# A change to a kernel

A Trainium2 kernel in raw Bass. Each change is traced through the code before it is run; then its result is given, and at the end why.

## The inputs

From the reference program:

~~~python
kernel_name = 'mk_conv_seq_d2_conv_nchw512_54bc01'
~~~

The reference program's inputs, by name, type and shape:

~~~text
x: float32 [8, 512, 32, 32]
L0_conv_norm_w: float32 [512]
L0_conv_norm_b: float32 [512]
L0_conv_qkv_w: float32 [1536, 512]
L0_conv_qkv_b: float32 [1536]
L0_conv_proj_w: float32 [512, 512]
L0_conv_proj_b: float32 [512]
L1_conv_norm_w: float32 [512]
L1_conv_norm_b: float32 [512]
L1_conv_proj_w: float32 [1536, 512]
L1_conv_proj_b: float32 [1536]
L1_conv_out_w: float32 [512, 512]
L1_conv_out_b: float32 [512]
~~~

## The kernel

This version passes the check below. Parts that the changes do not touch are left out, as marked.

~~~python
from contextlib import ExitStack
import numpy as np
import concourse.bass as bass
from concourse import mybir
F32 = mybir.dt.float32
F32R = mybir.dt.float32r
I32 = mybir.dt.int32
ALU = mybir.AluOpType
ACT = mybir.ActivationFunctionType
AX = mybir.AxisListType
P = 128
B = 8
LAYERS = 2
C = 512
T = 1024
H = 8
D = C // H
KT = C // P
HALF = 512
NT = T // P
TILES = H * NT
PASSES = LAYERS * B
GROUP = 2 * P
GROUPS = TILES // 2
BLK = T // P
PAIRS = H // 2
PT_STEPS = 2 * NT
NORM_GROUPS = 32
EPS = 1e-5
SCALE = 1.0 / np.sqrt(D)
RSQRT_SEED = 0x5F3759DF
LO_CREDIT, SUM_CREDIT, SPLIT_CREDIT, OUT_CREDIT, PV_CREDIT, STORE_CREDIT = 2, 1, 4, 8, 1, 1
CHAIN = 20
LATER_QK_N = [3] * 12 + [2, 2, 2, 6]
LATER_QK = [sum(LATER_QK_N[m // 4 * 4:m]) for m in range(PT_STEPS)]
def build(nc, x, wqk, wv, wp, bqk, bv, bo, nw, nb, consts, out):
    mid = nc.dram_tensor("layer0_out", (B, C, T), F32, kind="Internal").ap()
    with ExitStack() as ctx:
        base = [(nc.sbuf_base + 63) // 64 * 64]
        def sb(name, shape, dt, at=None):
            size = int(np.prod(shape[1:])) * 4
            where = base[0] if at is None else at
            t = nc.alloc_sbuf_tensor_at(name, shape, dt, offset=where)
            if at is None:
                base[0] += (size + 31) // 32 * 32
            return t
        def sem(name):
            return ctx.enter_context(nc.semaphore(name))
        def f32(ap):
            return ap.bitcast(F32)
        wp_hi = sb("wp_hi", [P, KT, C], F32R)
        wp_at = base[0]
        wp_lo = sb("wp_lo", [P, KT, C], F32R)
        wp_raw = sb("wp_raw", [P, KT, C], F32, at=wp_at)
        pt_hi = sb("pt_hi", [P, 2, BLK, GROUP], F32R)
        pt_lo = sb("pt_lo", [P, 2, BLK, GROUP], F32R)
        wv_raw = [sb(f"wv_raw{s}", [P, C], F32) for s in range(2)]
        wqk_hi = [sb(f"wqk_hi{s}", [P, KT, P], F32R) for s in range(2)]
        wqk_at = [base[0] + s * KT * P * 4 for s in range(2)]
        wqk_lo = [sb(f"wqk_lo{s}", [P, KT, P], F32R) for s in range(2)]
        wqk_raw = [sb(f"wqk_raw{s}", [P, KT, P], F32, at=wqk_at[s]) for s in range(2)]
        xn_hi = sb("xn_hi", [P, KT, T], F32R)
        x_at = base[0]
        xn_lo = sb("xn_lo", [P, KT, T], F32R)
        x_raw = sb("x_raw", [P, KT, T], F32, at=x_at)
        qk = sb("qk", [P, T], F32)
        q_st = [sb(f"q_st{s}", [P, T], F32R) for s in range(2)]
        kh_st = [sb(f"kh_st{s}", [P, T], F32R) for s in range(2)]
        kl_st = [sb(f"kl_st{s}", [P, T], F32R) for s in range(2)]
        q2_st = [sb(f"q2_st{s}", [P, T], F32R) for s in range(2)]
        v_raw = sb("v_raw", [P, BLK, C], F32)
        v_st = [sb(f"v_st{s}", [P, BLK, 2 * D], F32R) for s in range(2)]
        attn = sb("attn", [P, T], F32)
        o_part = [sb(f"o_part{s}", [P, GROUP], F32) for s in range(2)]
        a_hi = sb("a_hi", [P, PAIRS, T], F32R)
        a_lo = sb("a_lo", [P, PAIRS, T], F32R)
        probs = [sb(f"probs{s}", [P, T], F32) for s in range(2)]
        stage = probs + [sb(f"stage{s}", [P, T], F32) for s in range(2)]
        const_sb = sb("const_sb", [P, 2 * P], F32)
        ident, group_mean = const_sb[:, 0:P], const_sb[:, P:2 * P]
        bqk_sb = sb("bqk_sb", [P, LAYERS * H], F32)
        bqk_sc = sb("bqk_sc", [P, LAYERS * H], F32)
        bo_sb = sb("bo_sb", [P, LAYERS * KT], F32)
        bv_sb = sb("bv_sb", [P, LAYERS * KT], F32)
        nw_sb = sb("nw_sb", [P, LAYERS * KT], F32)
        nb_sb = sb("nb_sb", [P, LAYERS * KT], F32)
        row_stats = sb("row_stats", [P, 16], F32)
        qk_scale = row_stats[:, 12:13]
        row_min, row_sum, row_rcp = (row_stats[:, 4 * n:4 * n + 4] for n in range(3))
        bn_part = sb("bn_part", [P, KT, 12], F32)
        bn = sb("bn", [P, KT, 2], F32)
        gmean = sb("gmean", [P, KT], F32)
        work = sb("work", [P, KT], F32)
        spread = sb("spread", [P, KT], F32)
        var_eps = sb("var_eps", [P, KT], F32)
        neg_half = sb("neg_half", [P, KT], F32)
        seed = sb("seed", [P, KT], I32)
        rstd_bits = sb("rstd_bits", [P, KT], I32)
        rstd = rstd_bits[:, :].bitcast(F32)
        norm_a = sb("norm_a", [P, KT], F32)
        norm_b = sb("norm_b", [P, KT], F32)
        scratch = sb("scratch", [P, 8], F32)
        assert base[0] <= nc.sbuf_usable_end, (base[0], nc.sbuf_usable_end)
        wv_hi = pt_hi[:, :, :, :].rearrange("p a b c -> p (a b c)")[:, 0:KT * C].rearrange("p (k n) -> p k n", k=KT)
        wv_lo = pt_lo[:, :, :, :].rearrange("p a b c -> p (a b c)")[:, 0:KT * C].rearrange("p (k n) -> p k n", k=KT)
        ps_s = ctx.enter_context(nc.psum_tensor("ps_s", [P, 2, T], F32))
        ps_t = ctx.enter_context(nc.psum_tensor("ps_t", [P, 2, HALF], F32))
        ps_o = ctx.enter_context(nc.psum_tensor("ps_o", [P, HALF], F32))
        ps_g = ctx.enter_context(nc.psum_tensor("ps_g", [P, HALF], F32))
        s_bank = [ps_s[:, n // 2, (n % 2) * HALF:(n % 2 + 1) * HALF] for n in range(4)]
        t_bank = [ps_t[:, n, :] for n in range(2)]
        o_bank, g_bank = ps_o[:, :], ps_g[:, :]
        stat_bank = t_bank[1]
        out_bank = s_bank + t_bank + [g_bank, o_bank]
        qk_bank = {0: s_bank[0:2], 1: s_bank[2:4]}
        v_bank = 2 * (t_bank + [g_bank, o_bank])
        const_loaded = sem("const_loaded")
        x_loaded = [sem(f"x_loaded{c}") for c in range(KT)]
        wqk_loaded = [sem(f"wqk_loaded{s}") for s in range(2)]
        wp_loaded = sem("wp_loaded")
        wv_loaded = [sem(f"wv_loaded{s}") for s in range(2)]
        q_moved = sem("q_moved")
        stacked = [sem(f"stacked{s}") for s in range(2)]
        res_loaded = sem("res_loaded")
        res_loaded_p = sem("res_loaded_p")
        out_stored = sem("out_stored")
# ... lines 127 to 141 left out
        v_hi_done = sem("v_hi_done")
        v_ready = sem("v_ready")
        scores_ready = sem("scores_ready")
        min_ready = sem("min_ready")
# ... lines 146 to 150 left out
        lo_ready = sem("lo_ready")
        pv_done = sem("pv_done")
        part_ready = sem("part_ready")
        attn_ready = sem("attn_ready")
# ... lines 155 to 163 left out
        waits_passed = sem("waits_passed")
        def within(value, low, high):
            return value.with_bounds(min_val=low, max_val=high)
        def next_pass(i):
            return within(i + 1 - (i + 1) // PASSES, 0, PASSES - 1)
        def lo_at(n, half):
            return 2 * n + half + 1 + LO_CREDIT
        def sum_at(g):
            return g + 1 + SUM_CREDIT
        def a_at(pair, k):
            return 4 * pair + k + 1 + SPLIT_CREDIT
        def pv_at(g):
            return g + 1 + PV_CREDIT
        def stored_before(i):
            return 64 * i + STORE_CREDIT
        def out_at(i, q):
            return 8 * i + q + 1 + OUT_CREDIT
        def wait_alone(eng, semaphore, value):
            eng.wait_ge(semaphore, value)
            eng.sem_inc(waits_passed, 1)
        block = ctx.enter_context(nc.Block())
        @block.sync
        def _(sp):
            def load_x(source, image):
                for c in range(KT):
                    sp.dma_start(x_raw[:, c, :], source[image, c * P:(c + 1) * P, :]).then_inc(x_loaded[c], 16)
            def load_wqk(row, s):
                sp.dma_start(wqk_raw[s][:, :, :], wqk[row, :, :, :]).then_inc(wqk_loaded[s], 16)
            def load_wv(layer, k):
                sp.dma_start(wv_raw[k % 2][:, :], wv[layer, k, :, :]).then_inc(wv_loaded[k % 2], 16)
            def load_wp(layer):
                sp.dma_start(wp_raw[:, :, :], wp[layer, :, :, :].rearrange("k p n -> p k n")).then_inc(wp_loaded, 16)
            def stack(hd, s):
                sp.wait_ge(qk_split, 2 * hd + 2)
                sp.dma_start(f32(q_st[s][0:D, :]), f32(kh_st[s][0:D, :])).then_inc(q_moved, 16)
                sp.dma_start(f32(q_st[s][D:P, :]), f32(kl_st[s][0:D, :])).then_inc(q_moved, 16)
                sp.dma_start(f32(q2_st[s][D:P, :]), f32(kh_st[s][0:D, :])).then_inc(q_moved, 16)
                sp.wait_ge(q_moved, 48 * (hd + 1))
                sp.dma_start(f32(kh_st[s][0:D, :]), f32(kh_st[s][D:P, :])).then_inc(stacked[s], 16)
                sp.dma_start(f32(kl_st[s][0:D, 0:HALF]), f32(kl_st[s][D:P, 0:HALF])).then_inc(stacked[s], 16)
            def load_res(i, o, done):
                with sp.If(i < B):
                    sp.dma_start(stage[o][:, :], x[within(i, 0, B - 1), o * P:(o + 1) * P, :]).then_inc(done, 16)
                with sp.Else():
                    sp.dma_start(stage[o][:, :], mid[within(i - B, 0, B - 1), o * P:(o + 1) * P, :]).then_inc(done, 16)
            load_x(x, 0)
            sp.dma_start(const_sb[:, :], consts).then_inc(const_loaded, 16)
            sp.dma_start(bqk_sb[:, :], bqk).then_inc(const_loaded, 16)
            sp.dma_start(bo_sb[:, :], bo).then_inc(const_loaded, 16)
            sp.dma_start(nw_sb[:, :], nw).then_inc(const_loaded, 16)
            sp.dma_start(nb_sb[:, :], nb).then_inc(const_loaded, 16)
            sp.dma_start(bv_sb[:, :], bv).then_inc(const_loaded, 16)
# ... lines 216 to 222 left out
            with sp.Fori(0, PASSES) as i:
# ... lines 224 to 229 left out
                stack(hd0, 0)
                with sp.Fori(0, PAIRS - 1) as p:
                    for e in range(2):
                        hh = 2 * p + e
                        wait_alone(sp, qk_acc, 2 * (hd0 + hh + 2))
                        if e == 0:
                            load_wqk(within(layer * H + hh + 3, 0, LAYERS * H - 1), 1)
                        else:
                            with sp.If(p < PAIRS - 2):
                                load_wqk(within(layer * H + hh + 3, 0, LAYERS * H - 1), 0)
# ... lines 240 to 252 left out
                for k in range(2):
                    sp.wait_ge(wv_ready, KT * i + k + 3)
                    load_wv(next_layer, k)
                wait_alone(sp, transposed, 2 * TILES * (i + 1))
                load_res(i, 0, res_loaded_p)
                load_res(i, 1, res_loaded_p)
# ... lines 259 to 272 left out
        def _(pool):
            def split_wqk(hd, s, pair):
                wait_alone(pool, wqk_loaded[s], 16 * (pair + 1))
                nc.gpsimd.tensor_scalar(wqk_hi[s][:, :, :], wqk_raw[s][:, :, :], 1.0, 1.0, ALU.mult, ALU.mult).then_inc(wqk_hi_done, 1)
                pool.wait_ge(wqk_hi_done, hd + 1)
                nc.gpsimd.tensor_tensor(wqk_lo[s][:, :, :], wqk_raw[s][:, :, :], f32(wqk_hi[s][:, :, :]),
                                        ALU.subtract).then_inc(wqk_ready, 1)
            def split_wv(seq, k):
                wait_alone(pool, wv_loaded[k % 2], 16 * (2 * seq + k // 2 + 1))
                nc.gpsimd.tensor_scalar(wv_hi[:, k, :], wv_raw[k % 2][:, :], 1.0, 1.0, ALU.mult, ALU.mult).then_inc(wv_hi_done, 1)
                pool.wait_ge(wv_hi_done, KT * seq + k + 1)
                nc.gpsimd.tensor_tensor(wv_lo[:, k, :], wv_raw[k % 2][:, :], f32(wv_hi[:, k, :]),
                                        ALU.subtract).then_inc(wv_ready, 1)
            def split_wp(layer, k):
                wait_alone(pool, wp_loaded, 16 * (layer + 1))
                nc.gpsimd.tensor_scalar(wp_hi[:, k, :], wp_raw[:, k, :], 1.0, 1.0, ALU.mult, ALU.mult).then_inc(wp_hi_done, 1)
                pool.wait_ge(wp_hi_done, KT * layer + k + 1)
                nc.gpsimd.tensor_tensor(wp_lo[:, k, :], wp_raw[:, k, :], f32(wp_hi[:, k, :]),
                                        ALU.subtract).then_inc(wp_ready, 1)
            def split_qk(hd, s, half):
                cols = slice(half * HALF, (half + 1) * HALF)
                wait_alone(pool, qk_evac, 2 * hd + half + 1)
                nc.gpsimd.tensor_scalar(kh_st[s][:, cols], qk[:, cols], 1.0, 1.0, ALU.mult, ALU.mult).then_inc(qk_hi_done, 1)
                pool.wait_ge(qk_hi_done, 2 * hd + half + 1)
                nc.gpsimd.tensor_tensor(kl_st[s][:, cols], qk[:, cols], f32(kh_st[s][:, cols]),
                                        ALU.subtract).then_inc(qk_split, 1)
            def v_low(hd, hh, s):
                pool.wait_ge(v_hi_done, hd + 1)
                nc.gpsimd.tensor_tensor(v_st[s][:, :, D:2 * D], v_raw[:, :, bass.ds(hh * D, D)],
                                        f32(v_st[s][:, :, 0:D]), ALU.subtract).then_inc(v_ready, 1)
            def normalise(n, m):
                wait_alone(pool, rcp_ready, n + 1)
                nc.gpsimd.tensor_scalar(probs[m % 2][:, :], probs[m % 2][:, :], row_rcp[:, m % 4:m % 4 + 1], 1.0,
                                        ALU.mult, ALU.mult).then_inc(probs_ready, 1)
            def x_normalise(seq, c):
                if c == 0:
                    wait_alone(pool, chain, CHAIN * (seq + 1))
                nc.gpsimd.tensor_scalar(x_raw[:, c, :], x_raw[:, c, :], norm_a[:, c:c + 1], norm_b[:, c:c + 1],
                                        ALU.mult, ALU.add).then_inc(xn_f32, 1)
            nc.gpsimd.memset(scratch[:, 4:6], 0.0).then_inc(a_ready, SPLIT_CREDIT)
            nc.gpsimd.memset(scratch[:, 6:8], 0.0).then_inc(out_stored, STORE_CREDIT)
            split_wqk(0, 0, 0)
            for c in range(KT):
# ... lines 316 to 319 left out
            def attn_split(pair, p, k):
                cols = slice(k * GROUP, (k + 1) * GROUP)
                src = attn[:, cols].rearrange("p (o t) -> p o t", o=1)
                hi, lo = a_hi[:, bass.ds(p, 1), cols], a_lo[:, bass.ds(p, 1), cols]
                pool.wait_ge(attn_ready, sum_at(8 * pair + 4 + k))
                pool.wait_ge(a_hi_done, 4 * pair + k + 1)
                nc.gpsimd.tensor_tensor(lo, src, f32(hi), ALU.subtract).then_inc(a_ready, 1)
            def pair_steps(i, p, last):
                pair = PAIRS * i + p
                tile = TILES * i + PT_STEPS * p
                for e in range(2):
                    hh = 2 * p + e
                    hd = H * i + hh
                    for j in range(NT):
                        m = NT * e + j
                        if j == 1 and not (last and e == 1):
                            split_qk(hd + 1, 1 - e, 1)
                        if j == 3 and not (last and e == 1):
                            v_low(hd + 1, hh + 1, 1 - e)
                        if e == 1 and j in (5, 7):
                            attn_split(pair, p, (j - 5) // 2)
                        if j == 4 + e and not (last and e == 1):
                            split_wqk(hd + 3, 1 - e, pair + 1 + e)
                        if j == 6 and not last:
                            pool.wait_ge(scores_ready, tile + NT * (e + 1))
                            split_qk(hd + 2, e, 0)
                        if not (last and m + 2 >= PT_STEPS):
                            normalise(tile + m + 2, m + 2)
                attn_split(pair, p, 2)
                if last:
                    pool.wait_ge(pv_done, pv_at(8 * pair + 7))
                    split_wv(i + 1, 0)
                attn_split(pair, p, 3)
                if last:
                    split_wv(i + 1, 1)
                    for c in range(KT):
                        x_normalise(i + 1, c)
                    for k in range(2, KT):
                        split_wv(i + 1, k)
            with pool.Fori(0, PASSES) as i:
# ... lines 360 to 366 left out
                split_qk(hd0 + 1, 1, 0)
                normalise(TILES * i, 0)
                normalise(TILES * i + 1, 1)
                v_low(hd0, 0, 0)
                with pool.Fori(0, PAIRS - 1) as p:
                    pair_steps(i, p, False)
                pair_steps(i, PAIRS - 1, True)
        @block.scalar
        def _(act):
            def evac_qk(hd, col, half, bank, before):
                if before:
                    act.wait_ge(qk_split, 2 * hd + half - 1)
                wait_alone(act, qk_acc, 2 * hd + half + 1)
                nc.scalar.activation(qk[:, half * HALF:(half + 1) * HALF], bank, ACT.Identity,
                                     bias=bqk_sc[:, bass.ds(col, 1)], scale=qk_scale[:, :]).then_inc(qk_evac, 1)
            def v_high(hd, hh, s, groups):
                if groups is not None:
                    act.wait_ge(pv_done, pv_at(groups - 1))
                nc.scalar.copy(v_st[s][:, :, 0:D], v_raw[:, :, bass.ds(hh * D, D)]).then_inc(v_hi_done, 1)
            def exponential(n, m, old):
                act.wait_ge(min_ready, n + 1)
                if old is not None:
                    act.wait_ge(transposed, old)
                nc.scalar.activation(probs[m % 2][:, :], ps_s[:, m % 2, :], ACT.Exp, bias=row_min[:, m % 4:m % 4 + 1],
                                     scale=-1.0, accum_out=row_sum[:, m % 4:m % 4 + 1]).then_inc(exp_ready, 1)
            def high_part(n, m, half):
                act.wait_ge(transposed, 2 * n + half + 1)
                nc.scalar.copy(pt_hi[:, m // 2 % 2, 4 * half:4 * half + 4, (m % 2) * P:(m % 2 + 1) * P],
                               ps_t[:, half, :].rearrange("p (b t) -> p b t", b=4)).then_inc(hi_ready, 1)
            def other_half(g, k):
                src, dst = (slice(D, P), slice(0, D)) if k < 4 else (slice(0, D), slice(D, P))
                act.wait_ge(pv_done, pv_at(g))
                nc.scalar.copy(o_part[k % 2][dst, :], ps_o[src, 0:GROUP]).then_inc(part_ready, 1)
            def x_high(seq, c):
                act.wait_ge(xn_f32, KT * seq + c + 1)
                nc.scalar.copy(xn_hi[:, c, :], x_raw[:, c, :]).then_inc(xn_hi_done, 1)
            def attn_high(pair, p, k):
                cols = slice(k * GROUP, (k + 1) * GROUP)
                act.wait_ge(attn_ready, sum_at(8 * pair + 4 + k))
                nc.scalar.copy(a_hi[:, bass.ds(p, 1), cols],
                               attn[:, cols].rearrange("p (o t) -> p o t", o=1)).then_inc(a_hi_done, 1)
            for c in range(KT):
                x_high(0, c)
            act.wait_ge(setup_done, 2)
            def pair_steps(i, p, last):
                pair = PAIRS * i + p
                tile = TILES * i + PT_STEPS * p
                col = (i // B) * H
                for e in range(2):
                    hh = 2 * p + e
                    hd = H * i + hh
                    for j in range(NT):
                        m = NT * e + j
                        if not last and m >= 4 and m % 2 == 0:
                            other_half(8 * pair + m // 2 - 2, m // 2 - 2)
                        high_part(tile + m, m, 0)
                        high_part(tile + m, m, 1)
                        if m == PT_STEPS - 1 or last and m >= 3 and m % 2 == 1:
                            other_half(8 * pair + (m - 3) // 2, (m - 3) // 2)
                        if not (last and m + 2 >= PT_STEPS):
                            exponential(tile + m + 2, m + 2, 2 * (tile + m) + 2)
                        if j in (3, 7) and not last:
                            evac_qk(hd + 2, col + hh + 2, j // 4, g_bank, True)
                        if j == 2 and not (last and e == 1):
                            v_high(hd + 1, hh + 1, 1 - e, 4 * hd)
                        if e == 1 and j in (4, 6):
                            attn_high(pair, p, (j - 4) // 2)
                attn_high(pair, p, 2)
                other_half(8 * pair + 7, 7)
                attn_high(pair, p, 3)
                if last:
                    for c in range(KT):
                        x_high(i + 1, c)
            with act.Fori(0, PASSES) as i:
                hd0 = H * i
                col = (i // B) * H
                evac_qk(hd0, col, 0, qk_bank[0][0], False)
                evac_qk(hd0, col, 1, qk_bank[0][1], False)
                evac_qk(hd0 + 1, col + 1, 0, qk_bank[1][0], True)
                evac_qk(hd0 + 1, col + 1, 1, qk_bank[1][1], True)
                act.wait_ge(out_stored, stored_before(i))
                exponential(TILES * i, 0, None)
                exponential(TILES * i + 1, 1, None)
                act.wait_ge(v_evac, 8 * i + 8)
                v_high(hd0, 0, 0, None)
                with act.Fori(0, PAIRS - 1) as p:
                    pair_steps(i, p, False)
                pair_steps(i, PAIRS - 1, True)
        @block.vector
        def _(dve):
            def smallest(n, m):
                dve.wait_ge(scores_ready, n + 1)
                nc.vector.tensor_reduce(row_min[:, m % 4:m % 4 + 1], ps_s[:, m % 2, :], AX.X, ALU.min).then_inc(min_ready, 1)
            def reciprocal(n, m):
                dve.wait_ge(exp_ready, n + 1)
                nc.vector.reciprocal(row_rcp[:, m % 4:m % 4 + 1], row_sum[:, m % 4:m % 4 + 1]).then_inc(rcp_ready, 1)
            def low_part(n, m, half):
                dve.wait_ge(hi_ready, 2 * n + half + 1)
                place = (slice(None), m // 2 % 2, slice(4 * half, 4 * half + 4), slice((m % 2) * P, (m % 2 + 1) * P))
                nc.vector.tensor_tensor(pt_lo[place], ps_t[:, half, :].rearrange("p (b t) -> p b t", b=4),
                                        f32(pt_hi[place]), ALU.subtract).then_inc(lo_ready, 1)
            def add_halves(pair, lay, p, k):
                rows = slice(0, D) if k < 4 else slice(D, P)
                cols = slice((k % 4) * GROUP, (k % 4 + 1) * GROUP)
                dve.wait_ge(part_ready, 8 * pair + k + 1)
                if k < 4:
                    dve.wait_ge(a_ready, a_at(pair - 1, k))
                nc.vector.scalar_tensor_tensor(out=attn[rows, cols], in0=ps_o[rows, 0:GROUP],
                                               scalar=bv_sb[rows, bass.ds(lay * KT + p, 1)], in1=o_part[k % 2][rows, :],
                                               op0=ALU.add, op1=ALU.add).then_inc(attn_ready, 1)
            def half_stats(seq, c):
                dve.wait_ge(x_loaded[c], 16 * (seq + 1))
                nc.vector.bn_stats(bn_part[:, c, 0:6], x_raw[:, c, 0:HALF])
                nc.vector.bn_stats(bn_part[:, c, 6:12], x_raw[:, c, HALF:T]).then_inc(half_stat_ready, 1)
            def channel_stats(seq, c):
                wait_alone(dve, half_stat_ready, KT * seq + c + 1)
                nc.vector.bn_aggr(bn[:, c, :], bn_part[:, c, :]).then_inc(stat_ready, 1)
            def link(ins, seq, k):
                ins.then_inc(chain, 1)
                dve.wait_ge(chain, CHAIN * seq + k)
            def group_spread(seq):
                dve.wait_ge(stat_sum, 2 * seq + 1)
                link(nc.vector.tensor_copy(gmean[:, :], stat_bank[:, 0:KT]), seq, 1)
                link(nc.vector.tensor_tensor(work[:, :], bn[:, :, 0], gmean[:, :], ALU.subtract), seq, 2)
                link(nc.vector.tensor_tensor(work[:, :], work[:, :], work[:, :], ALU.mult), seq, 3)
                link(nc.vector.tensor_tensor(spread[:, :], work[:, :], bn[:, :, 1], ALU.add), seq, 4)
            def norm_coefs(seq, lay):
                dve.wait_ge(stat_sum, 2 * seq + 2)
                link(nc.vector.tensor_scalar(var_eps[:, :], stat_bank[:, KT:2 * KT], EPS, None, ALU.add), seq, 5)
                link(nc.vector.tensor_scalar(neg_half[:, :], var_eps[:, :], -0.5, None, ALU.mult), seq, 6)
                link(nc.vector.tensor_scalar(seed[:, :], var_eps[:, :].bitcast(I32), 1, None,
                                             ALU.logical_shift_right), seq, 7)
                link(nc.vector.tensor_scalar(rstd_bits[:, :], seed[:, :], -1.0, float(RSQRT_SEED),
# ... lines 500 to 509 left out
            def x_low(seq, c):
                dve.wait_ge(xn_hi_done, KT * seq + c + 1)
                nc.vector.tensor_tensor(xn_lo[:, c, :], x_raw[:, c, :], f32(xn_hi[:, c, :]),
                                        ALU.subtract).then_inc(xn_ready, 1)
            def evac_v(i, b):
                dve.wait_ge(v_acc, 8 * i + b + 1)
                nc.vector.tensor_copy(v_raw[:, b, :], v_bank[b]).then_inc(v_evac, 1)
            def output(i, lay, q):
                o, cols = q // 2, slice((q % 2) * HALF, (q % 2 + 1) * HALF)
                dve.wait_ge(proj_acc, 8 * i + q + 1)
                dve.wait_ge(res_loaded_p if o < 2 else res_loaded, 32 * (i + 1))
                nc.vector.scalar_tensor_tensor(out=stage[o][:, cols], in0=out_bank[q],
                                               scalar=bo_sb[:, bass.ds(lay * KT + o, 1)], in1=stage[o][:, cols],
                                               op0=ALU.add, op1=ALU.add).then_inc(out_ready, 1)
            nc.vector.memset(scratch[:, 0:1], 0.0).then_inc(lo_ready, LO_CREDIT)
            nc.vector.memset(scratch[:, 1:2], 0.0).then_inc(attn_ready, SUM_CREDIT)
            nc.vector.memset(scratch[:, 2:3], 0.0).then_inc(out_ready, OUT_CREDIT)
            nc.vector.memset(scratch[:, 3:4], 0.0).then_inc(pv_done, PV_CREDIT)
            nc.vector.memset(qk_scale[0:D, :], -SCALE)
            nc.vector.memset(qk_scale[D:P, :], 1.0).then_inc(setup_done, 1)
            for c in range(KT):
                half_stats(0, c)
# ... lines 532 to 537 left out
            dve.wait_ge(setup_done, 1)
            nc.vector.tensor_scalar(bqk_sc[:, :], bqk_sb[:, :], qk_scale[:, :], None, ALU.mult).then_inc(setup_done, 1)
            for c in range(KT):
                x_low(0, c)
            def pair_steps(i, lay, p, last):
                pair = PAIRS * i + p
                tile = TILES * i + PT_STEPS * p
                for m in range(PT_STEPS):
                    if not last and m >= 4 and m % 2 == 0:
                        add_halves(pair, lay, p, m // 2 - 2)
                    if not (last and m + 2 >= PT_STEPS):
                        smallest(tile + m + 2, m + 2)
                    low_part(tile + m, m, 0)
                    low_part(tile + m, m, 1)
                    if m == PT_STEPS - 1 or last and m >= 3 and m % 2 == 1:
                        add_halves(pair, lay, p, (m - 3) // 2)
                    if not (last and m + 2 >= PT_STEPS):
                        reciprocal(tile + m + 2, m + 2)
                    if last and m == PT_STEPS - 2:
                        half_stats(i + 1, 0)
                if last:
                    for c in range(1, KT):
                        half_stats(i + 1, c)
                        channel_stats(i + 1, c - 1)
                    channel_stats(i + 1, KT - 1)
                    group_spread(i + 1)
                add_halves(pair, lay, p, 7)
            with dve.Fori(0, PASSES) as i:
# ... lines 566 to 581 left out
                for q in range(3, 8):
                    output(i, lay, q)
        @block.tensor
        def _(pe):
            def mac(bank, stat, mov, n, first, last):
                hi_lo = ((0, 0), (0, 1), (1, 0))[n % 3]
                return nc.tensor.matmul(bank, stat[hi_lo[0]](n // 3), mov[hi_lo[1]](n // 3), start=first, stop=last)
            def qk_part(half, bank, s, lo, hi):
                stat = (lambda k: wqk_hi[s][:, k, :], lambda k: wqk_lo[s][:, k, :])
                mov = tuple((lambda k, xn=xn: xn[:, k, half * HALF:(half + 1) * HALF]) for xn in (xn_hi, xn_lo))
                for n in range(lo, hi):
                    mm = mac(bank, stat, mov, n, n == 0, n == 3 * KT - 1)
                if hi == 3 * KT:
                    mm.then_inc(qk_acc, 1)
            def values(b, lo=0, hi=3 * KT):
                stat = tuple((lambda k, xn=xn: xn[:, k, b * P:(b + 1) * P]) for xn in (xn_hi, xn_lo))
                mov = (lambda k: wv_hi[:, k, :], lambda k: wv_lo[:, k, :])
                for n in range(lo, hi):
                    mm = mac(v_bank[b], stat, mov, n, n == 0, n == 3 * KT - 1)
                if hi == 3 * KT:
                    mm.then_inc(v_acc, 1)
            def project(q, lo, hi):
                o, half = q // 2, q % 2
                stat = tuple((lambda k, w=w: w[:, k, o * P:(o + 1) * P]) for w in (wp_hi, wp_lo))
                mov = tuple((lambda k, a=a: a[:, k, half * HALF:(half + 1) * HALF]) for a in (a_hi, a_lo))
                for n in range(lo, hi):
                    mm = mac(out_bank[q], stat, mov, n, n == 0, n == 3 * KT - 1)
                if hi == 3 * KT:
                    mm.then_inc(proj_acc, 1)
            def scores(m, s):
                tile = slice((m % NT) * P, (m % NT + 1) * P)
                top, low = slice(0, D), slice(D, P)
                first, second = slice(0, HALF), slice(HALF, T)
                for cols in (first, second):
                    nc.tensor.matmul(ps_s[:, m % 2, cols], q_st[s][:, tile], kh_st[s][:, cols], start=True, stop=False)
                nc.tensor.matmul(ps_s[:, m % 2, first], q_st[s][top, tile], kl_st[s][top, first], start=False, stop=True)
                mm = nc.tensor.matmul(ps_s[:, m % 2, second], q2_st[s][low, tile], kl_st[s][low, second],
                                      start=False, stop=True)
                mm.then_inc(scores_ready, 1)
            def transpose(n, m):
                pe.wait_ge(probs_ready, n + 1)
                for half in range(2):
                    pe.wait_ge(lo_ready, lo_at(n - 1, half))
                    for b in range(4):
                        mm = nc.tensor.transpose(ps_t[:, half, b * P:(b + 1) * P],
                                                 probs[m % 2][:, (4 * half + b) * P:(4 * half + b + 1) * P], ident)
                    mm.then_inc(transposed, 1)
            def weigh(tile, g, hd, k, lo, hi):
                if lo == 0:
                    pe.wait_ge(attn_ready, sum_at(g - 1))
                    pe.wait_ge(v_ready, hd + 1)
                    pe.wait_ge(lo_ready, lo_at(tile + 2 * k + 1, 1))
                for b in range(lo, hi):
                    v = v_st[k // 4][:, b, :]
                    nc.tensor.matmul(ps_o[:, 0:GROUP], v, pt_hi[:, k % 2, b, :], start=(b == 0), stop=False)
                    mm = nc.tensor.matmul(ps_o[:, 0:GROUP], v, pt_lo[:, k % 2, b, :], start=False, stop=(b == BLK - 1))
                if hi == BLK:
                    mm.then_inc(pv_done, 1)
            def group_average(seq, what, cols):
                nc.tensor.matmul(stat_bank[:, cols], group_mean, what, start=True, stop=True).then_inc(stat_sum, 1)
            def average_means(seq):
                pe.wait_ge(stat_ready, KT * (seq + 1))
                group_average(seq, bn[:, :, 0], slice(0, KT))
            def average_spreads(seq):
                pe.wait_ge(chain, CHAIN * seq + 4)
                group_average(seq, spread[:, :], slice(KT, 2 * KT))
            pe.wait_ge(const_loaded, 16 * 6)
            average_means(0)
            average_spreads(0)
            def later_qk(i, m, hd, e, j):
                if m == 0:
                    pe.wait_ge(v_evac, 8 * i + 8)
                if j == 0:
                    pe.wait_ge(wqk_ready, hd + 3)
                if j % 4 == 0:
                    pe.wait_ge(qk_evac, 2 * (hd + 2) + j // 4)
                qk_part(j // 4, g_bank, e, LATER_QK[m], LATER_QK[m] + LATER_QK_N[m])
            def pair_steps(i, p, last):
                pair = PAIRS * i + p
                tile = TILES * i + PT_STEPS * p
                for e in range(2):
                    hh = 2 * p + e
                    hd = H * i + hh
                    for j in range(NT):
                        m = NT * e + j
                        if not (last and m + 2 >= PT_STEPS):
                            pe.wait_ge(exp_ready, tile + m + 1)
                            s = (m + 2) // NT % 2
                            if j == NT - 2:
                                pe.wait_ge(stacked[s], 32 * (4 * i + p + 1 + e))
                            scores(m + 2, s)
                        elif m == PT_STEPS - 2:
                            pe.wait_ge(exp_ready, tile + m + 1)
                            project(0, 0, 3)
                        else:
                            project(0, 3, 6)
                        transpose(tile + m, m)
                        if not last and m < PT_STEPS - 1:
                            later_qk(i, m, hd, e, j)
                        if last and m == 0:
                            pe.wait_ge(wp_ready, KT * (i // B + 1))
                            pe.wait_ge(qk_evac, 2 * H * (i + 1))
                            pe.wait_ge(a_ready, a_at(PAIRS * i + 1, 3))
                            project(6, 0, 6)
                        if last and m == 1:
                            pe.wait_ge(a_ready, a_at(PAIRS * i + 2, 3))
                            project(6, 6, 9)
                        if m >= 2:
                            k = (m - 2) // 2
                            weigh(tile, 8 * pair + k, H * i + 2 * p + k // 4, k, 4 * (m % 2), 4 * (m % 2) + 4)
                        if not last and m == PT_STEPS - 1:
                            later_qk(i, m, hd, e, j)
            with pe.Fori(0, PASSES) as i:
                hd0 = H * i
                pe.wait_ge(wqk_ready, hd0 + 1)
                for half in range(2):
                    pe.wait_ge(out_ready, out_at(i - 1, half))
                    for k in range(KT):
                        if half == 0:
                            pe.wait_ge(xn_ready, KT * i + k + 1)
                        qk_part(half, qk_bank[0][half], 0, 3 * k, 3 * k + 3)
                for b in range(4):
# ... lines 704 to 709 left out
                for half in range(2):
                    qk_part(half, qk_bank[1][half], 1, 0, 3 * KT)
                pe.wait_ge(stacked[0], 32 * (4 * i + 1))
                scores(0, 0)
                for b in (4, 5):
                    pe.wait_ge(v_evac, 8 * i + b - 3)
                    values(b)
                pe.wait_ge(qk_evac, 2 * hd0 + 4)
                scores(1, 0)
                for b in (6, 7):
                    pe.wait_ge(v_evac, 8 * i + b - 3)
                    values(b)
                wait_alone(pe, v_evac, 8 * i + 6)
                with pe.Fori(0, PAIRS - 1) as p:
                    pair_steps(i, p, False)
                    pair = PAIRS * i + p
                    weigh(TILES * i + PT_STEPS * p, 8 * pair + 7, H * i + 2 * p + 1, 7, 0, BLK)
                pair_steps(i, PAIRS - 1, True)
                pe.wait_ge(exp_ready, TILES * (i + 1))
                project(0, 6, 9)
                for q in (1, 2):
                    project(q, 0, 9)
                weigh(TILES * i + PT_STEPS * (PAIRS - 1), GROUPS * (i + 1) - 1, H * i + H - 1, 7, 0, BLK)
                wait_alone(pe, lo_ready, lo_at(TILES * (i + 1) - 1, 1))
                average_means(i + 1)
                project(3, 0, 9)
                average_spreads(i + 1)
                project(4, 0, 9)
                pe.wait_ge(a_ready, a_at(PAIRS * i + 3, 3))
                for q in range(5):
                    project(q, 9, 12)
                pe.wait_ge(chain, CHAIN * (i + 2))
                project(5, 0, 12)
                project(6, 9, 12)
                project(7, 0, 12)
def kernel(**inputs):
    import concourse.bacc as bacc
    from concourse.bass_utils import run_bass_kernel_spmd
    def both(name0, name1):
        return np.stack([np.asarray(inputs["L0_conv_" + name0]), np.asarray(inputs["L1_conv_" + name1])])
    def columns(a):
        return np.ascontiguousarray(a.reshape(-1, P).T)
    qkv = both("qkv_w", "proj_w").reshape(LAYERS, H, 3, D, C)
    qkv_b = both("qkv_b", "proj_b").reshape(LAYERS, H, 3, D)
# ... lines 754 to 773 left out
    args = [nc.dram_tensor("in_" + n, a.shape, mybir.dt.from_np(a.dtype), kind="ExternalInput").ap()
            for n, a in arrays.items()]
    out = nc.dram_tensor("out", (B, C, T), F32, kind="ExternalOutput").ap()
# ... lines 777 to 780 left out
~~~

## The check

Each version is built for the chip and then run in the instruction-level simulator with its race detector on. The run must end, and the outputs must be finite and agree with the reference within bounds. A version can fail by a data race, a semaphore race, a deadlock, NaN or inf, wrong values, a read of memory that it has not written, or a refusal by the build. The simulator fills memory that was never written with NaN and refuses most reads of bytes that still belong to an earlier tile. The race detector takes semaphore waits and drains, with what follows from them, as order. Queue order serves between TensorE's matmuls and transposes, except in the row-tile case below; on another engine it does not order a compute instruction's write after an earlier compute instruction's read, whatever the distance. It also counts as data races, when nothing orders them, two engines on one PSUM bank and 32-partition quadrant, reads included; two matmuls from different row tiles of one tiling mode into one bank and quadrant; and two Pool instructions in which different Q7 cores both read or both write the same 16 partitions, the cores being counted from each operand's start partition. A wait on an engine's compute instruction covers its earlier compute instructions. Most reads of SBUF or PSUM bytes last written under another tensor's name are refused, padding included.

## Change 1, to the kernel above

~~~diff
--- before.py
+++ after.py
@@ -67,7 +67,6 @@
         q_st = [sb(f"q_st{s}", [P, T], F32R) for s in range(2)]
         kh_st = [sb(f"kh_st{s}", [P, T], F32R) for s in range(2)]
         kl_st = [sb(f"kl_st{s}", [P, T], F32R) for s in range(2)]
-        q2_st = [sb(f"q2_st{s}", [P, T], F32R) for s in range(2)]
         v_raw = sb("v_raw", [P, BLK, C], F32)
         v_st = [sb(f"v_st{s}", [P, BLK, 2 * D], F32R) for s in range(2)]
         attn = sb("attn", [P, T], F32)
@@ -84,9 +83,10 @@
         bv_sb = sb("bv_sb", [P, LAYERS * KT], F32)
         nw_sb = sb("nw_sb", [P, LAYERS * KT], F32)
         nb_sb = sb("nb_sb", [P, LAYERS * KT], F32)
-        row_stats = sb("row_stats", [P, 16], F32)
-        qk_scale = row_stats[:, 12:13]
-        row_min, row_sum, row_rcp = (row_stats[:, 4 * n:4 * n + 4] for n in range(3))
+        qk_scale = sb("qk_scale", [P, 1], F32)
+        row_min = sb("row_min", [P, 4], F32)
+        row_sum = sb("row_sum", [P, 4], F32)
+        row_rcp = sb("row_rcp", [P, 4], F32)
         bn_part = sb("bn_part", [P, KT, 12], F32)
         bn = sb("bn", [P, KT, 2], F32)
         gmean = sb("gmean", [P, KT], F32)
@@ -197,10 +197,9 @@
                 sp.wait_ge(qk_split, 2 * hd + 2)
                 sp.dma_start(f32(q_st[s][0:D, :]), f32(kh_st[s][0:D, :])).then_inc(q_moved, 16)
                 sp.dma_start(f32(q_st[s][D:P, :]), f32(kl_st[s][0:D, :])).then_inc(q_moved, 16)
-                sp.dma_start(f32(q2_st[s][D:P, :]), f32(kh_st[s][0:D, :])).then_inc(q_moved, 16)
-                sp.wait_ge(q_moved, 48 * (hd + 1))
+                sp.wait_ge(q_moved, 32 * (hd + 1))
                 sp.dma_start(f32(kh_st[s][0:D, :]), f32(kh_st[s][D:P, :])).then_inc(stacked[s], 16)
-                sp.dma_start(f32(kl_st[s][0:D, 0:HALF]), f32(kl_st[s][D:P, 0:HALF])).then_inc(stacked[s], 16)
+                sp.dma_start(f32(kl_st[s][0:D, :]), f32(kl_st[s][D:P, :])).then_inc(stacked[s], 16)
             def load_res(i, o, done):
                 with sp.If(i < B):
                     sp.dma_start(stage[o][:, :], x[within(i, 0, B - 1), o * P:(o + 1) * P, :]).then_inc(done, 16)
@@ -609,34 +608,46 @@
                 if hi == 3 * KT:
                     mm.then_inc(proj_acc, 1)
             def scores(m, s):
-                tile = slice((m % NT) * P, (m % NT + 1) * P)
-                top, low = slice(0, D), slice(D, P)
-                first, second = slice(0, HALF), slice(HALF, T)
-                for cols in (first, second):
-                    nc.tensor.matmul(ps_s[:, m % 2, cols], q_st[s][:, tile], kh_st[s][:, cols], start=True, stop=False)
-                nc.tensor.matmul(ps_s[:, m % 2, first], q_st[s][top, tile], kl_st[s][top, first], start=False, stop=True)
-                mm = nc.tensor.matmul(ps_s[:, m % 2, second], q2_st[s][low, tile], kl_st[s][low, second],
-                                      start=False, stop=True)
+                j = m % NT
+                for half in range(2):
+                    cols = slice(half * HALF, (half + 1) * HALF)
+                    nc.tensor.matmul(ps_s[:, m % 2, cols], q_st[s][:, j * P:(j + 1) * P], kh_st[s][:, cols],
+                                     start=True, stop=False)
+                    mm = nc.tensor.matmul(ps_s[:, m % 2, cols], q_st[s][:, j * P:(j + 1) * P], kl_st[s][:, cols],
+                                          start=False, stop=True)
                 mm.then_inc(scores_ready, 1)
-            def transpose(n, m):
+            def transpose(m, c):
+                mm = nc.tensor.transpose(ps_t[:, c // 4, (c % 4) * P:(c % 4 + 1) * P],
+                                         probs[m % 2][:, c * P:(c + 1) * P], ident)
+                if c % 4 == 3:
+                    mm.then_inc(transposed, 1)
+            def weigh_high(k, b):
+                mm = nc.tensor.matmul(ps_o[:, 0:GROUP], v_st[k // 4][:, b, :], pt_hi[:, k % 2, b, :],
+                                      start=(b == 0), stop=(b == BLK - 1))
+                if b == BLK - 1:
+                    mm.then_inc(pv_done, 1)
+            def weigh_low(k, b):
+                nc.tensor.matmul(ps_o[0:D, 0:GROUP], v_st[k // 4][:, b, 0:D], pt_lo[:, k % 2, b, :],
+                                 start=False, stop=False)
+            def group_free(tile, g, hd, k):
+                pe.wait_ge(attn_ready, sum_at(g - 1))
+                pe.wait_ge(v_ready, hd + 1)
+                pe.wait_ge(lo_ready, lo_at(tile + 2 * k + 1, 1))
+            def transpose_and_weigh(n, m, k):
                 pe.wait_ge(probs_ready, n + 1)
-                for half in range(2):
-                    pe.wait_ge(lo_ready, lo_at(n - 1, half))
-                    for b in range(4):
-                        mm = nc.tensor.transpose(ps_t[:, half, b * P:(b + 1) * P],
-                                                 probs[m % 2][:, (4 * half + b) * P:(4 * half + b + 1) * P], ident)
-                    mm.then_inc(transposed, 1)
-            def weigh(tile, g, hd, k, lo, hi):
-                if lo == 0:
-                    pe.wait_ge(attn_ready, sum_at(g - 1))
-                    pe.wait_ge(v_ready, hd + 1)
-                    pe.wait_ge(lo_ready, lo_at(tile + 2 * k + 1, 1))
-                for b in range(lo, hi):
-                    v = v_st[k // 4][:, b, :]
-                    nc.tensor.matmul(ps_o[:, 0:GROUP], v, pt_hi[:, k % 2, b, :], start=(b == 0), stop=False)
-                    mm = nc.tensor.matmul(ps_o[:, 0:GROUP], v, pt_lo[:, k % 2, b, :], start=False, stop=(b == BLK - 1))
-                if hi == BLK:
-                    mm.then_inc(pv_done, 1)
+                for c in range(BLK):
+                    if c % 4 == 0:
+                        pe.wait_ge(lo_ready, lo_at(n - 1, c // 4))
+                    transpose(m, c)
+                    if k is not None and m % 2 == 1:
+                        weigh_low(k, c)
+            def last_group(tile, g, hd):
+                group_free(tile, g, hd, 7)
+                weigh_high(7, 0)
+                for b in range(BLK):
+                    weigh_low(7, b)
+                for b in range(1, BLK):
+                    weigh_high(7, b)
             def group_average(seq, what, cols):
                 nc.tensor.matmul(stat_bank[:, cols], group_mean, what, start=True, stop=True).then_inc(stat_sum, 1)
             def average_means(seq):
@@ -675,7 +686,8 @@
                             project(0, 0, 3)
                         else:
                             project(0, 3, 6)
-                        transpose(tile + m, m)
+                        k = (m - 2) // 2 if m >= 2 else None
+                        transpose_and_weigh(tile + m, m, k)
                         if not last and m < PT_STEPS - 1:
                             later_qk(i, m, hd, e, j)
                         if last and m == 0:
@@ -686,9 +698,12 @@
                         if last and m == 1:
                             pe.wait_ge(a_ready, a_at(PAIRS * i + 2, 3))
                             project(6, 6, 9)
-                        if m >= 2:
-                            k = (m - 2) // 2
-                            weigh(tile, 8 * pair + k, H * i + 2 * p + k // 4, k, 4 * (m % 2), 4 * (m % 2) + 4)
+                        if k is not None and m % 2 == 0:
+                            group_free(tile, 8 * pair + k, H * i + 2 * p + k // 4, k)
+                            for b in range(BLK - 1):
+                                weigh_high(k, b)
+                        elif k is not None:
+                            weigh_high(k, BLK - 1)
                         if not last and m == PT_STEPS - 1:
                             later_qk(i, m, hd, e, j)
             with pe.Fori(0, PASSES) as i:
@@ -723,13 +738,13 @@
                 with pe.Fori(0, PAIRS - 1) as p:
                     pair_steps(i, p, False)
                     pair = PAIRS * i + p
-                    weigh(TILES * i + PT_STEPS * p, 8 * pair + 7, H * i + 2 * p + 1, 7, 0, BLK)
+                    last_group(TILES * i + PT_STEPS * p, 8 * pair + 7, H * i + 2 * p + 1)
                 pair_steps(i, PAIRS - 1, True)
                 pe.wait_ge(exp_ready, TILES * (i + 1))
                 project(0, 6, 9)
                 for q in (1, 2):
                     project(q, 0, 9)
-                weigh(TILES * i + PT_STEPS * (PAIRS - 1), GROUPS * (i + 1) - 1, H * i + H - 1, 7, 0, BLK)
+                last_group(TILES * i + PT_STEPS * (PAIRS - 1), GROUPS * (i + 1) - 1, H * i + H - 1)
                 wait_alone(pe, lo_ready, lo_at(TILES * (i + 1) - 1, 1))
                 average_means(i + 1)
                 project(3, 0, 9)
~~~

### Trace

**Step 1. The hunks.**
- h1 removes `q2_st` (two slots of [P, T]).
- h2 replaces the single `row_stats` tensor by `qk_scale` [P,1] and `row_min`, `row_sum`, `row_rcp` [P,4].
- h3 changes `stack`: two copies on `q_moved` instead of three, the wait becomes `32 * (hd + 1)`, and the `kl_st` copy covers all T columns.
- h4 rewrites `scores`: four K=128 matmuls, with `q_st` stationary for both `kh_st` and `kl_st`, into `ps_s`.
- h5 splits `transpose`/`weigh` into `transpose`, `weigh_high`, `weigh_low`, `group_free`, `transpose_and_weigh` and `last_group`. It touches `ps_t`, `ps_o`, `pt_hi`, `pt_lo`, `v_st`, `transposed` and `pv_done`.
- h6 and h7 change `pair_steps` on the PE: lows go between the transposes at odd m, highs 0..6 come at even m, and high 7 at odd m.
- h8 uses `last_group` for k=7 in both places.

**Step 2. Names and space.** `q2_st` is used only in `stack` and `scores`, and both uses are gone. Its removal frees 8192 B per partition. The row tensors grow from 64 B to 4 × 32 = 128 B. Space shrinks, so no sum is needed. The printed users of the row tensors index `[:, m % 4:m % 4 + 1]` and `qk_scale[:, :]`, legal on [P,4] and [P,1].

**Step 3. First writes of the row tensors.** Is `qk_scale` complete before it is read? Memsets on 0:D and D:P precede `.then_inc(setup_done, 1)`; a wait on the second covers the first. DVE waits `setup_done` 1 and ACT waits 2. `row_min` is written by `smallest` and read after `min_ready`. `row_sum` comes from `accum_out` and is read after `exp_ready`. `row_rcp` is read on Pool after `rcp_ready`. Every byte has a writer under its new name.

**Step 4. Counts in `stack`.** Each head adds 32 to `q_moved`. For hd=0 the wait is 32, for hd=1 it is 64, for hd=127 it is 4096. Both copies must fully land, because the Trainium skill's page on DMA says only the full increment means landed; the wait equals the sum of all increments issued so far, so a partial count cannot meet it. The next head's copies are issued after this wait, so no foreign increments fill it. `stacked[s]` still gets 2 × 16 per head, matching `32 * (4 * i + p + 1 + e)`.

**Step 5. The wider `kl_st` copy.** It overwrites `kl_st[0:D, HALF:T]`, which held the query's low part. The reader of that part is `q_st[s][D:P, :]` <- `kl_st[s][0:D, :]`, finished by the `q_moved` wait. Source and destination partitions are disjoint. Can Pool's rewrite for head hd+2 meet this copy or the PE's reads? `split_qk(hd + 2, e, 0)` follows `pool.wait_ge(scores_ready, tile + NT * (e + 1))`. For i=0, p=0, e=0 that is 8: all of head 0's scores, each issued behind `stacked[0]`. The half-1 rewrite comes later on Pool and inherits that order. At a pass start the split of hd0 sits in left-out lines, but its inputs are evacuated after a further pass of PE work.

**Step 6. Values of the scores.** `q_st` is [q_hi; q_lo], `kh_st` [k_hi; k_hi], `kl_st` [k_lo; k_lo]. The two matmuls give q_hi·k_hi + q_lo·k_hi + q_hi·k_lo + q_lo·k_lo, the full product. Previously the lowest term was absent. Per half, `start=True` comes first and `start=False` adds in the same bank. The last matmul carries `scores_ready`, and matmuls complete in order. Row tiles of 64 are no longer used here, so no row-tile hazard is added.

**Step 7. Accumulation in `ps_o`, first trips.** m=0,1: k is None, transposes only. m=2: k=0; transposes, then `group_free` waits the previous group's add, `v_ready` and `lo_at(tile + 1, 1)`, then highs 0..6. High 0 has `start=True` over M=128, clearing all four quadrants. m=3: k=(3-2)//2=0; c=0..7 alternates a transpose with `weigh_low(0, c)`, then high 7 with `pv_done`. Eight highs and eight lows, each once. Do the lows start before the clear? No, high 0 was at m=2. Middle trip m=8,9: k=3 on `v_st[0]`; m=10: k=4 on `v_st[1]`. Last trip m=14,15: k=6.

**Step 8. k=7.** `last_group` issues high 0 (start), lows 0..7, highs 1..7. The final one increments `pv_done`, so each group still gives exactly one increment. `wv_hi`/`wv_lo` occupy slot 0 only (2048 of 4096 elements); Pool's `split_wv(i + 1, 0)` waits `pv_at(8 * pair + 7)`, after every low.

**Step 9. The narrower low matmul.** `v_st[.., b, 0:D]` is K=128, M=64, and the output `ps_o[0:D, 0:GROUP]` has N=256 in one bank, starting at partition 0. Types match the high matmul. It writes quadrants 0 and 1, where the bits were set by high 0, so it adds. The rows D:P keep v_lo·p_hi only; v_lo·p_lo is dropped. `other_half` and `add_halves` sum both halves, giving v_hi·p_hi + v_lo·p_hi + v_hi·p_lo. The lost term is second order in the split, like the lo·lo term that `mac` omits. Queue order serves, since all are full row tiles.

**Step 10. Overwrite of the `pt` slots.** Group 0 reads slot 0 through m=3. Tile 4 rewrites slot 0 in `high_part` after `transposed` for tile 4, and that transpose is issued after high 7 of m=3; the wait covers the earlier PE reads. `low_part` follows via `hi_ready`. At m=3 tiles 2,3 write slot 1, not the slot the lows read. For k=7 (slot 1) the next rewrite is at m=2 of the next pair, after `last_group`; k=6 (slot 0) ends before the next m=0 transpose.

**Step 11. Overwrite of `v_st`.** `v_high(hd + 1, ..., 1 - e, 4 * hd)` waits `pv_at(4 * hd - 1)`. For e=1 in pair 0 that is group 3, whose high 7 at m=9 follows all its lows. `v_low` follows `v_hi_done`.

**Step 12. Waits and cycles.** Could lows between the transposes block? They hold no waits. `lo_at(n - 1, c // 4)` occurs at c=0 and 4, as in the old halves. `transposed` increments at c=3 and 7: two per tile. ACT at m=4 needs `pv_done` of group 0, reached at the end of PE m=3, which needs `lo_ready` of tile 2 and `probs_ready` of tile 3, both earlier on their engines. In the last pair ACT needs group 0 after `high_part(3)`; the PE needs nothing later to finish m=3. `last_group` needs group 6's add; DVE makes it at m=15 after its low parts, from a `pv_done` issued before `later_qk`. No cycle forms.

**Step 13. Bank sharing.** In `other_half` ACT reads `ps_o` only after `pv_done`, in `add_halves` DVE after `part_ready`, and the next high 0 waits `sum_at(g - 1)`. The lows of k lie between high 0 and high 7 of that k, so they touch `ps_o` only inside the protected interval. `ps_t` keeps its hi, lo, transpose chain per half.

**Step 14. Left-out lines.** `kernel` and `norm_coefs` are partly left out, as are some stack calls; nothing printed makes them depend on a removed name.

**Step 15. Forecast.** No fault was found. The riskiest new access is `weigh_low` at odd m, reading `pt_lo` and adding to `ps_o[0:D]` away from its own waits. It is closed by `group_free` at the preceding even m, and by `weigh_high(k, BLK - 1)`, which carries `pv_done` behind the lows. The version is expected to pass, with a small residual risk in unseen lines and numeric bounds.

Verdict before the run: it passes the check (chance of passing: 88 in 100).

### Result

The version passed the check. It also gave the right result on a Trainium2 chip.

## Why change 1 passed

A near version failed with a data race:

~~~text
PsumBankConflict: PSUM bank conflict (core 0): PE WRITE(ps_o) and the earlier Activation READ(ps_o) both use PSUM bank 6, partitions 64-95, and nothing orders them: the earlier instruction is Activation instruction #26 and engine PE is only synchronized with Activation instructions through #23.
Prior Instruction I-1341 : ACT TensorCopy wait:S[pv_done]>=R[Activation_tmp_1338] out=[dt.float32@o_part0_76_set:[[256, 64], [1, 256]]] in=[dt.float32@ps_o_set+32768:[[512, 64], [1, 256]]]  update:S[part_ready]++1
[cut]
~~~

From that version to this one (the hunks that bear on the fault; 2 others are left out):

~~~diff
--- before.py
+++ after.py
@@ -30,5 +30,5 @@
 SCALE = 1.0 / np.sqrt(D)
 RSQRT_SEED = 0x5F3759DF
-LO_CREDIT, SUM_CREDIT, SPLIT_CREDIT, OUT_CREDIT, PV_CREDIT, STORE_CREDIT = 2, 2, 4, 8, 1, 1
+LO_CREDIT, SUM_CREDIT, SPLIT_CREDIT, OUT_CREDIT, PV_CREDIT, STORE_CREDIT = 2, 1, 4, 8, 1, 1
 CHAIN = 20
 LATER_QK_N = [3] * 12 + [2, 2, 2, 6]
@@ -112,6 +112,4 @@
         o_bank, g_bank = ps_o[:, :], ps_g[:, :]
         stat_bank = t_bank[1]
-        def o_half(k):
-            return ps_o[:, (k % 2) * GROUP:(k % 2 + 1) * GROUP]
         out_bank = s_bank + t_bank + [g_bank, o_bank]
         qk_bank = {0: s_bank[0:2], 1: s_bank[2:4]}
@@ -398,5 +396,5 @@
                 src, dst = (slice(D, P), slice(0, D)) if k < 4 else (slice(0, D), slice(D, P))
                 act.wait_ge(pv_done, pv_at(g))
-                nc.scalar.copy(o_part[k % 2][dst, :], o_half(k)[src, :]).then_inc(part_ready, 1)
+                nc.scalar.copy(o_part[k % 2][dst, :], ps_o[src, 0:GROUP]).then_inc(part_ready, 1)
             def x_high(seq, c):
                 act.wait_ge(xn_f32, KT * seq + c + 1)
@@ -473,5 +471,5 @@
                 if k < 4:
                     dve.wait_ge(a_ready, a_at(pair - 1, k))
-                nc.vector.scalar_tensor_tensor(out=attn[rows, cols], in0=o_half(k)[rows, :],
+                nc.vector.scalar_tensor_tensor(out=attn[rows, cols], in0=ps_o[rows, 0:GROUP],
                                                scalar=bv_sb[rows, bass.ds(lay * KT + p, 1)], in1=o_part[k % 2][rows, :],
                                                op0=ALU.add, op1=ALU.add).then_inc(attn_ready, 1)
@@ -625,29 +623,23 @@
                     mm.then_inc(transposed, 1)
             def weigh_high(k, b):
-                mm = nc.tensor.matmul(o_half(k), v_st[k // 4][:, b, :], pt_hi[:, k % 2, b, :],
+                mm = nc.tensor.matmul(ps_o[:, 0:GROUP], v_st[k // 4][:, b, :], pt_hi[:, k % 2, b, :],
                                       start=(b == 0), stop=(b == BLK - 1))
                 if b == BLK - 1:
                     mm.then_inc(pv_done, 1)
             def weigh_low(k, b):
-                nc.tensor.matmul(o_half(k)[0:D, :], v_st[k // 4][:, b, 0:D], pt_lo[:, k % 2, b, :],
+                nc.tensor.matmul(ps_o[0:D, 0:GROUP], v_st[k // 4][:, b, 0:D], pt_lo[:, k % 2, b, :],
                                  start=False, stop=False)
             def group_free(tile, g, hd, k):
-                pe.wait_ge(attn_ready, sum_at(g - 2))
+                pe.wait_ge(attn_ready, sum_at(g - 1))
                 pe.wait_ge(v_ready, hd + 1)
                 pe.wait_ge(lo_ready, lo_at(tile + 2 * k + 1, 1))
-            def transpose_and_weigh(n, m, tile, g, hd, k):
-                b0 = 4 * (m % 2)
+            def transpose_and_weigh(n, m, k):
                 pe.wait_ge(probs_ready, n + 1)
-                pe.wait_ge(lo_ready, lo_at(n - 1, 0))
-                for c in range(4):
+                for c in range(BLK):
+                    if c % 4 == 0:
+                        pe.wait_ge(lo_ready, lo_at(n - 1, c // 4))
                     transpose(m, c)
-                if k is not None and b0 == 0:
-                    group_free(tile, g, hd, k)
-                    weigh_high(k, 0)
-                pe.wait_ge(lo_ready, lo_at(n - 1, 1))
-                for c in range(4):
-                    transpose(m, 4 + c)
-                    if k is not None:
-                        weigh_low(k, b0 + c)
+                    if k is not None and m % 2 == 1:
+                        weigh_low(k, c)
             def last_group(tile, g, hd):
                 group_free(tile, g, hd, 7)
~~~

The easiest place to break was the single bank behind `ps_o`. ACT and DVE read it for each group, and the PE then starts the next group with `weigh_high(k, 0)`. The line that protects it is `pe.wait_ge(attn_ready, sum_at(g - 1))` in `group_free`. With `SUM_CREDIT` 1 it waits for g + 1, which is one credit and g adds, so group g-1 is already added. That add follows `part_ready`, so ACT's copy is complete too. The lows add no wait because they lie between high 0 and high 7 of their own group.

The near version put alternate groups in the two column halves through `o_half(k)` and waited `sum_at(g - 2)` with credit 2. The value was again g + 1, but two credits leave only g - 1 adds, so group g-1 could still be read. The message names a PE write of `ps_o` against ACT's earlier read (`[[512, 64], [1, 256]]`, into `o_part0`) in bank 6, partitions 64-95. This is likely the `other_half` copy of the group before. Disjoint columns do not help: the stated check, the message and the Trainium skill's PSUM page all forbid two engines on one bank and quadrant, reads included.

The trace in hindsight. The forecast was right. Step 13 decided it: it names `pv_done`, `part_ready` and the `sum_at(g - 1)` wait as what keeps readers and writer of `ps_o` apart, and the last of these, waiting for group g-1's add, is what the near version lacked. Step 12 supports it by finding no cycle from that stricter wait at `last_group`; it did not recount the wait for k=1, which also closes: `add_halves` for group 0 comes at m=4 before DVE's low parts, or at m=3 in the last pair. Step 5 rested partly on left-out lines for the split of `hd0` at a pass start, and step 14 on unseen lines. The simulator pass settles those doubts for the check, and the chip run gave the right result.

To carry over. When a PSUM accumulator is split into column halves to overlap groups, recount the release wait together with its credit, and require all other engines' reads of that bank and quadrant, not just of that half, to be finished before the next write.
